# A change to a kernel

A Trainium2 kernel in raw Bass. Each change is traced through the code before it is run; then its result is given, and at the end why.

## The inputs

From the reference program:

~~~python
kernel_name = 'mk_flamingo_gated_d2_seqx_r8_0ed603'
~~~

The reference program's inputs, by name, type and shape:

~~~text
x: float32 [32, 64, 128]
ctx_1024: float32 [32, 64, 128]
mask_Bx1xS2_ik1: int32 [32, 1, 64]
g_xattn: float32 [2]
g_ffn: float32 [2]
L0_ffn_U1: float32 [128, 32]
L0_ffn_V1: float32 [32, 512]
L0_ffn_b1: float32 [512]
L0_ffn_U2: float32 [512, 32]
L0_ffn_V2: float32 [32, 128]
L0_ffn_b2: float32 [128]
L1_xattn_Wq: float32 [128, 128]
L1_xattn_bq: float32 [128]
L1_xattn_Wk: float32 [128, 128]
L1_xattn_bk: float32 [128]
L1_xattn_Wv: float32 [128, 128]
L1_xattn_bv: float32 [128]
L1_xattn_Wo: float32 [128, 128]
L1_xattn_bo: float32 [128]
L1_ffn_in_proj_w: float32 [384, 128]
L1_ffn_in_proj_b: float32 [384]
L1_ffn_out_proj_w: float32 [128, 128]
L1_ffn_out_proj_b: float32 [128]
L1_ffn_ln1_g: float32 [128]
L1_ffn_ln1_b: float32 [128]
L1_ffn_ln2_g: float32 [128]
L1_ffn_ln2_b: float32 [128]
L1_ffn_wg: float32 [128, 8]
L1_ffn_w1: float32 [8, 128, 512]
L1_ffn_b1: float32 [8, 512]
L1_ffn_w2: float32 [8, 512, 128]
L1_ffn_b2: float32 [8, 128]
~~~

## The kernel

This version passes the check below. Parts that the changes do not touch are left out, as marked.

~~~python
from contextlib import ExitStack
import concourse.bass as bass
from concourse import mybir
F32 = mybir.dt.float32
BF16 = mybir.dt.bfloat16
I32 = mybir.dt.int32
I16 = mybir.dt.int16
ALU = mybir.AluOpType
ACT = mybir.ActivationFunctionType
AX_X = mybir.AxisListType.X
P = 128
D = 128
NB, NS = 32, 64
T = NB * NS // P
G = 4
TG = T // G
# ... lines 17 to 19 left out
FC = 4
H0 = 16
HD0 = D // H0
H1, HD1 = 4, 32
L, N = 32, 64
E = 8
CAP = NB * NS // E
EPS = 1e-5
SCALE_A = 1.0 / 16.0 ** 0.5
KEEP_A = 1.0 / (1.0 - 0.1 / (128 * 256))
SCALE_C = float(HD0) ** -0.5
SCALE_D = float(HD1) ** -0.5
# ... lines 32 to 38 stand in the diff
J_WC = J_VT3 + 1
# ... lines 40 to 50 stand in the diff
        def sem(name):
            return ctx.enter_context(nc.semaphore(name))
        def row(v):
            return v.rearrange("(o n) -> o n", o=1)
        def spread(ap, k):
            return ap.unsqueeze(1).to_broadcast([P, k, ap.shape[1]])
        def along(ap, k):
            return ap.unsqueeze(len(ap.shape)).to_broadcast([*ap.shape, k])
        ps = ctx.enter_context(nc.psum_tensor("ps", [P, 8, 512], F32))
# ... lines 60 to 67 stand in the diff
        mv = sb("mv", [P, T, 2])
        veps = sb("veps", [P, T])
        rstd = sb("rstd", [P, T])
# ... lines 71 to 73 left out
        ctxv = sb("ctxv", [P, T, D])
        xnl = ctxv[:, :, :].rearrange("p t d -> p (t d)").rearrange("p (n l) -> p n l", l=L)
        hat = ctxv
# ... lines 77 to 82 left out
        wT = sb("wT", [P, 4, D])
        col = sb("col", [P, NCOLS])
# ... lines 85 to 87 left out
        ffi = sb("ffi", [R, P + FC * P])
        w1c = sb("w1c", [P, FC, P])
        v2 = ffw[:, 0, :]
        u2 = ffw[:, 1, :].rearrange("p (c r) -> p c r", c=FC)
# ... lines 92 to 98 stand in the diff
        w1T = sb("w1T", [P, E, FC, P + 1])
        wc = sb("wc", [P, E, D])
        wcT = sb("wcT", [P, E, P + 1])
        mb2s = sb("mb2s", [E, D])
        c8 = sb("c8", [E, D])
# ... lines 104 to 116 left out
        vd = x1
        oT = xT[:, :].rearrange("p (n l) -> p n l", l=L)
        pd = ctxT[:, :].rearrange("p (g r m) -> p g r m", g=G, m=L)
# ... lines 120 to 122 left out
        rsd = sb("rsd", [P, G, H1 * TG])
# ... lines 124 to 131 left out
        chosen = sb("chosen", [P, T, E], BF16)
# ... lines 133 to 135 left out
        gkT = sb("gkT", [P, P])
        c8blk = sb("c8blk", [P, TG, D])
        rep8 = sb("rep8", [E, T, E])
# ... lines 139 to 146 stand in the diff
        ld_ctx = [sem(f"ld_ctx{g}") for g in range(G)]
        ld_mask, ld_w, ld_col, ld_gate, ld_bo = (sem(n) for n in ("ld_mask", "ld_w", "ld_col", "ld_gate", "ld_bo"))
# ... lines 149 to 154 stand in the diff
            sem(n) for n in ("prep_filled", "prep_taken", "k_masked", "v_masked", "vo_ready", "c8_ready", "c8_filled"))
        gates_ready, bo_ready = sem("gates_ready"), sem("bo_ready")
        mbias_ready = sem("mbias_ready")
        dve_own = sem("dve_own")
        stats_ready, rstd_ready, norm_ready = (
            [sem(f"{n}{s}") for s in range(6)] for n in ("stats_ready", "rstd_ready", "norm_ready"))
        xT_filled, xT_ready = ([sem(f"{n}{s}") for s in range(4)] for n in ("xT_filled", "xT_ready"))
        vo_filled = sem("vo_filled")
        negmax_ready, prob_a, prob_c, shifted, exped, x1_ready, x3_ready = (
            sem(n) for n in ("negmax_ready", "prob_a", "prob_c", "shifted", "exped", "x1_ready", "x3_ready"))
        score_filled, probT_filled, probT_ready, pv_filled = (
            [sem(f"{n}{k}") for k in "ac"] for n in ("score_filled", "probT_filled", "probT_ready", "pv_filled"))
        w1_filled, w1_ready, low_out_filled, low_out_ready = (
            sem(n) for n in ("w1_filled", "w1_ready", "low_out_filled", "low_out_ready"))
        h_filled, h_ready, ffn_filled, xb2_ready = (
            sem(n) for n in ("h_filled", "h_ready", "ffn_filled", "xb2_ready"))
# ... lines 171 to 179 stand in the diff
            sem(n) for n in ("quad_ready", "rep_filled", "c8blk_ready", "gk_ready", "gkT_filled", "gkT_ready", "sum_ready"))
        hatT_filled, y1T_ready, lg_filled, lsh_ready, lexp_ready, chosen_ready, count_filled = (
            sem(n) for n in ("hatT_filled", "y1T_ready", "lg_filled", "lsh_ready", "lexp_ready",
                             "chosen_ready", "count_filled"))
        last_res_ready = sem("last_res_ready")
        odd_hat_ready = sem("odd_hat_ready")
        kept_ready, gate_ready, kept0_ready = (sem(n) for n in ("kept_ready", "gate_ready", "kept0_ready"))
        expert_filled, opened, selected, y1b_filled, xf_ready, res_ready = (
            sem(n) for n in ("expert_filled", "opened", "selected", "y1b_filled", "xf_ready", "res_ready"))
        def tiles(g):
            return range(g * TG, (g + 1) * TG)
# ... lines 191 to 198 stand in the diff
            c = (batch // 8 * TG + batch % 4) * P + batch % 8 // 4 * KEYS
            return slice(c, c + KEYS)
        def slot(t):
            return t // TG * TG + t % 2 * 2 + t % TG // 2
# ... lines 203 to 209 stand in the diff
                sp.dma_start(ctxv[:, grp(g), :], ctxt[:, grp(g), :]).then_inc(ld_ctx[g], 16)
            def load_ctxT(g):
                sp.dma_start(ctxT[:, g * GT:(g + 1) * GT], ctx_cols[:, g * GT:(g + 1) * GT]).then_inc(ld_ctxT[g], 16)
# ... lines 213 to 215 left out
            sp.dma_start(wT[:, :, :], xattn_w).then_inc(ld_w, 16)
            sp.dma_start(mrow[:, :], mask.rearrange("b o s -> o (b s)")).then_inc(ld_mask, 16)
# ... lines 218 to 226 left out
            sp.dma_start(ffi[:, :], ffn_in).then_inc(ld_inner, 16)
            sp.dma_start(ffw[:, :, :], ffn_w).then_inc(ld_ffn, 16)
            sp.dma_start(b2g[:, :], row(b2).to_broadcast([P, D])).then_inc(ld_b2, 16)
            sp.dma_start(bo16[:, :], row(bo).to_broadcast([P, D])).then_inc(ld_bo, 16)
# ... lines 231 to 247 stand in the diff
            def after(ins):
                own[0] += 1
                ins.then_inc(pool_own, 1)
                pool.wait_ge(pool_own, own[0])
            nc.gpsimd.memset(minus_half[:, :], -0.5)
            after(nc.gpsimd.memset(ident[:, :], 0.0))
            nc.gpsimd.affine_select(out=ident[:, :], in_=ident[:, :], compare_op=ALU.not_equal, fill=1.0,
                                    base=0, pattern=[[-1, P]], channel_multiplier=1).then_inc(ident_ready, 1)
            nc.gpsimd.memset(ones[:, :], 1.0).then_inc(ident_ready, 1)
            def rsqrt(s, g):
# ... lines 258 to 260 left out
            def rsqrt_shift(s, g):
# ... lines 262 to 264 left out
                nc.gpsimd.tensor_scalar(nmr[:, grp(g)], mrstd[:, grp(g)], -1.0, None, ALU.mult).then_inc(rstd_ready[s], 1)
            def mask_heads(buf, jobs, g):
                pool.wait_ge(prep_taken, jobs[g] + 1)
                v = buf[:, g * GT:(g + 1) * GT].rearrange("p (r h) -> p r h", h=H0)
                nc.gpsimd.tensor_tensor(v, v, spread(head_mask[:, :], GT // H0), ALU.mult).then_inc(
                    v_masked if jobs is J_VT else k_masked, 1)
            def add_b2(g):
                pool.wait_ge(x1_ready, g + 1)
# ... lines 273 to 287 stand in the diff
            after(nc.gpsimd.affine_select(out=head_mask[:, :], in_=head_mask[:, :], compare_op=ALU.is_ge, fill=0.0,
                                          base=HD0 - 1, pattern=[[HD0, H0]], channel_multiplier=-1))
            rsqrt(A, 0)
            rsqrt(A, 1)
            mask_heads(vmT, J_VT, 0)
            rsqrt(A, 2)
            rsqrt(A, 3)
# ... lines 295 to 301 left out
            nc.gpsimd.tensor_scalar(bo16[:, :], bo16[:, :], 1.0 / H0, None, ALU.mult).then_inc(bo_ready, 1)
# ... lines 303 to 313 left out
            rsqrt(C, 1)
            mask_heads(vmT, J_VT, 2)
            rsqrt(C, 2)
            pool.wait_ge(low_out_filled, G)
# ... lines 318 to 324 stand in the diff
            zero_keys(3)
            mask_heads(vmT, J_VT, 3)
            rsqrt(SA, 0)
# ... lines 328 to 353 stand in the diff
                    rsqrt_shift(LN2, g + 1)
                pool.wait_ge(norm_ready[LN2], g + 1)
                after(nc.gpsimd.tensor_tensor(hat[:, grp(g), :], hat[:, grp(g), :], spread(l2gb[:, :], TG), ALU.mult))
                nc.gpsimd.tensor_tensor(res[:, grp(g), :], hat[:, grp(g), :], xf[:, grp(g), :],
                                        ALU.add).then_inc(res_ready, 1)
            rsqrt(LN2, G - 1)
        @block.scalar
        def _(act):
            def take(j, dst, src, **kw):
                act.wait_ge(prep_filled, j + 1)
                fn = ACT.Identity if kw else ACT.Copy
                nc.scalar.activation(dst, src, fn, **kw).then_inc(prep_taken, 1)
# ... lines 366 to 377 left out
            def normalise(s, g, src, dst):
                act.wait_ge(rstd_ready[s], g + 1)
                for t in tiles(g):
                    ins = nc.scalar.activation(dst[:, t, :], src[:, t, :], ACT.Identity,
                                               bias=nmr[:, t:t + 1], scale=rstd[:, t:t + 1])
                ins.then_inc(norm_ready[s], 1)
# ... lines 384 to 386 left out
            def take_xT_by_n(g):
                act.wait_ge(xT_filled[SA], g + 1)
                nc.scalar.activation(xnl[:, :, 8 * g:8 * g + 8].rearrange("p n l -> p l n"),
                                     ps[:, g, :].rearrange("p (l n) -> p l n", n=N), ACT.Copy).then_inc(xT_ready[SA], 1)
# ... lines 391 to 403 left out
            def gelu(g, c):
                act.wait_ge(h_filled, g * FC + c + 1)
                nc.scalar.activation(hT[:, c, g * GT:(g + 1) * GT], ps[:, 4 + c % 2, :], ACT.Gelu_apprx_tanh,
                                     bias=col[:, FB1 + c:FB1 + c + 1], scale=1.0).then_inc(h_ready, 1)
# ... lines 408 to 418 left out
            def take_qc(g):
                act.wait_ge(qc_filled, g + 1)
                nc.scalar.activation(qcT[:, g * GT:(g + 1) * GT], ps[:, g, :], ACT.Identity,
                                     bias=col[:, BQ:BQ + 1], scale=1.0).then_inc(qc_ready, 1)
            def take_queries(g):
                act.wait_ge(qd_filled, g + 1)
                act.wait_ge(norm_ready[C], G)
                nc.scalar.activation(qdT[:, :, 8 * g:8 * g + 8], ps[:, g, :].rearrange("p (n l) -> p n l", n=N),
                                     ACT.Identity, bias=col[:, IPB:IPB + 1], scale=1.0).then_inc(qd_ready, 1)
            def take_key_blocks(g):
                act.wait_ge(kd_filled, g + 1)
                act.wait_ge(kblk_zero, FC)
                for h in range(H1 if g < 2 else 2):
                    hs = slice(HD1 * h, HD1 * h + HD1)
                    ins = nc.scalar.activation(kblk[hs, :, h, 8 * g:8 * g + 8],
                                               ps[hs, 7, :].rearrange("p (n l) -> p n l", n=N),
                                               ACT.Identity, bias=col[hs, IPB + 1:IPB + 2], scale=1.0)
# ... lines 436 to 442 stand in the diff
                ins.then_inc(od_ready, 1)
            def take_hatT(g):
                act.wait_ge(hatT_filled, g + 1)
                nc.scalar.activation(y1T[:, g * GT:(g + 1) * GT], ps[:, g, :], ACT.Identity,
                                     bias=col[:, L1B:L1B + 1], scale=col[:, L1G:L1G + 1]).then_inc(y1T_ready, 1)
            nc.scalar.dma_start(gates_in[:, :], gates4.rearrange("(o n) -> o n", o=1).to_broadcast([P, 4])).then_inc(ld_gate, 16)
            nc.scalar.dma_start(col[:, :], cols).then_inc(ld_col, 16)
            act.wait_ge(ld_gate, 16)
            nc.scalar.activation(gates[:, :], gates_in[:, :], ACT.Tanh).then_inc(gates_ready, 1)
            act.wait_ge(ld_col, 16)
# ... lines 453 to 528 left out
            def take_values(g):
                act.wait_ge(vd_filled, (1, 3, 2, 4)[g])
                nc.scalar.activation(vd[:, grp(g), :], ps[:, 4 + g, :].rearrange("p (i n) -> p i n", n=D),
                                     ACT.Copy).then_inc(vd_rest_ready, 1)
            def exp_d(g):
                act.wait_ge(sd_shifted, g + 1)
                v = pd[:, g, :, :]
                nc.scalar.activation(v, v, ACT.Exp, scale=SCALE_D).then_inc(sd_exped, 1)
            take_values(2)
            exp_d(0)
            exp_d(1)
# ... lines 540 to 554 stand in the diff
            act.wait_ge(quad_ready, 1)
            act.wait_ge(rep_filled, 1)
            for j in range(TG):
# ... lines 558 to 578 left out
        def _(pe):
            def mm(o, lhsT, rhs, start=True, stop=True):
                return nc.tensor.matmul(o, lhsT, rhs, start=start, stop=stop)
# ... lines 582 to 587 left out
            def x_transposes(s, g):
                pe.wait_ge(norm_ready[s], g + 1)
                transpose4(ps[:, g, :], lambda i: xn[:, g * TG + i, :]).then_inc(xT_filled[s], 1)
# ... lines 591 to 597 left out
            def prob_values(k, g):
# ... lines 599 to 603 left out
                else:
# ... lines 605 to 607 left out
                    if g > 0:
                        pe.wait_ge(x3_ready, g)
# ... lines 610 to 618 left out
            def wc_half(j, i):
                o = job(J_WC + j)
                pe.wait_ge(ld_w2, 16)
                pe.wait_ge(ld_w1, 16)
                e = W1_ORDER[2 * j + i]
                for c in range(FC):
                    ins = mm(o[:, i * (P + 1):(i + 1) * (P + 1)], w2s[:, e, c, :], w1T[:, e, c, :],
                             start=(c == 0), stop=(c == FC - 1))
                if i == 1:
                    ins.then_inc(prep_filled, 1)
            def back_job(j):
                o = job(J_BACK + j)
                if j > 0:
                    pe.wait_ge(prep_taken, J_WC + 4)
                transpose4(o, lambda i: wcT[:, W1_ORDER[4 * j + i], 0:P]).then_inc(prep_filled, 1)
            def kt_job(g):
                pe.wait_ge(ld_ctxT[g], 16)
                mm(job(J_KT[g]), wT[:, 0, :], ctxT[:, g * GT:(g + 1) * GT]).then_inc(prep_filled, 1)
            def vt_job(g):
                mm(job(J_VT[g]), wT[:, 1, :], ctxT[:, g * GT:(g + 1) * GT]).then_inc(prep_filled, 1)
# ... lines 639 to 666 left out
            def hidden(g, c):
                pe.wait_ge(w1_ready, 1)
                pe.wait_ge(xT_ready[B], g + 1)
                mm(ps[:, 4 + c % 2, :], w1c[:, c, :], xT[:, g * GT:(g + 1) * GT]).then_inc(h_filled, 1)
            def inner_weights(b):
                mm(ps[:, b, :], ffi[:, 0:P], ffi[:, P:P + FC * P]).then_inc(w1_filled, 1)
# ... lines 673 to 728 left out
            pe.wait_ge(prep_taken, 6)
# ... lines 730 to 790 left out
            pe.wait_ge(prep_taken, 8)
# ... lines 792 to 810 left out
            pe.wait_ge(prep_taken, J_WC + 1)
# ... lines 812 to 826 left out
            def self_values(g):
# ... lines 828 to 831 left out
                ins.then_inc(vd_filled, 1)
            pe.wait_ge(prep_taken, J_WC + 2)
            self_values(0)
            pe.wait_ge(x3_ready, G)
# ... lines 836 to 838 left out
            def head_scores(g):
                for i in range(TG):
                    for k in range(4):
                        n = 4 * (g * TG + i) + k
                        ins = mm(ps[L * k:L * k + L, g, i * P:(i + 1) * P], qdT[:, n, :],
                                 kblk[:, n, :, :].rearrange("p h m -> p (h m)"))
                ins.then_inc(sd_filled, 1)
            def head_values(g):
                pe.wait_ge(pdT_ready, g + 1)
# ... lines 848 to 864 stand in the diff
            pe.wait_ge(prep_taken, J_WC + 3)
            self_values(1)
# ... lines 867 to 891 stand in the diff
                elif before >= 0:
                    pe.wait_ge(selected, selected_by(*divmod(before, E)))
                for t in range(TG):
                    c = g * GT + t * P
                    ins = mm(ps[:, RING[i % len(RING)], t * P:(t + 1) * P], y1T[:, c:c + P], wc[:, e, :])
                ins.then_inc(expert_filled, 1)
            def logits(g):
                pe.wait_ge(y1T_ready, g + 1)
                for t in tiles(g):
                    ins = mm(ps[:, 4, t * E:(t + 1) * E], y1T[:, t * P:(t + 1) * P], wgs[:, :])
                return ins
            def hat_transposes(g):
                if g < 2:
                    pe.wait_ge(norm_ready[LN1], g + 1)
# ... lines 906 to 933 stand in the diff
                if g > 1:
                    pe.wait_ge(sum_ready, g - 1)
                rows = slice(TG * E * g, TG * E * (g + 1))
                mm(ps[:, y1b_bank(g), :], gkT[rows, :], c8blk[rows, :, :].rearrange("p i d -> p (i d)"), stop=False)
                for i, t in enumerate(tiles(g)):
# ... lines 939 to 945 stand in the diff
                    nc.tensor.transpose(ps[:, 4, 2 * P:3 * P], gk[:, :, :].rearrange("p t e -> p (t e)"),
                                        ident[:, :]).then_inc(gkT_filled, 1)
                if i == 7:
# ... lines 949 to 952 left out
        def _(dve):
            own = [0]
            def mark(ins):
                own[0] += 1
                ins.then_inc(dve_own, 1)
            def settle():
                dve.wait_ge(dve_own, own[0])
            def statistics(s, g, src):
                for t in tiles(g):
                    ins = nc.vector.bn_stats(stats[:, t, :], src[:, t, :])
                mark(ins)
                settle()
                for t in tiles(g):
                    ins = nc.vector.bn_aggr(mv[:, t, :], stats[:, t, :])
                mark(ins)
                settle()
                nc.vector.tensor_scalar(veps[:, grp(g)], mv[:, grp(g), 1], EPS, None, ALU.add).then_inc(stats_ready[s], 1)
            def normalise(s, g, src, dst, ready=None):
                dve.wait_ge(rstd_ready[s], g + 1)
                for t in tiles(g):
                    ins = nc.vector.tensor_scalar(dst[:, t, :], src[:, t, :], mv[:, t, 0:1], rstd[:, t:t + 1],
                                                  ALU.subtract, ALU.mult)
                ins.then_inc(ready or norm_ready[s], 1)
# ... lines 976 to 986 left out
            def take_key_blocks(g):
                dve.wait_ge(kd_filled, g + 1)
                dve.wait_ge(kblk_zero, FC)
# ... lines 990 to 995 left out
            def row_maxima(g):
                dve.wait_ge(score_filled[0], g + 1)
                mark(nc.vector.tensor_reduce(mx[:, grp(g), 0], ps[:, g, 0:TG * KEYS].rearrange("p (t k) -> p t k", k=KEYS),
                                             axis=AX_X, op=ALU.max))
                settle()
                nc.vector.tensor_scalar(negmax[:, grp(g)], mx[:, grp(g), 0], -SCALE_A, None,
                                        ALU.mult).then_inc(negmax_ready, 1)
# ... lines 1003 to 1016 left out
            def take_vo(g):
                dve.wait_ge(vo_filled, g + 1)
                dve.wait_ge(bo_ready, 1)
                nc.vector.tensor_tensor(vo[:, grp(g), :], ps[:, 7, :].rearrange("p (t n) -> p t n", n=D),
                                        spread(bo16[:, :], TG), ALU.add).then_inc(vo_ready, 1)
# ... lines 1022 to 1026 left out
            def shift_scores(g):
                dve.wait_ge(score_filled[1], g + 1)
                s = ps[:, g, 0:TG * KEYS]
                mark(nc.vector.tensor_reduce(mx[:, grp(g), :], s.rearrange("p (t j h) -> p t h j", h=H0, j=KEYS // H0),
                                             axis=AX_X, op=ALU.max))
                settle()
                nc.vector.tensor_tensor(prob[:, grp(g), :].rearrange("p t (j h) -> p t j h", h=H0),
                                        s.rearrange("p (t j h) -> p t j h", h=H0, j=KEYS // H0),
                                        over_keys(mx[:, grp(g), :]), ALU.subtract).then_inc(shifted, 1)
            def over_keys(v):
                return v.unsqueeze(2).to_broadcast([P, TG, KEYS // H0, H0])
            def weigh_scores(g):
                dve.wait_ge(exped, g + 1)
                mark(nc.vector.tensor_reduce(ssum[:, grp(g), :], prob[:, grp(g), :].rearrange("p t (j h) -> p t h j", h=H0),
                                             axis=AX_X, op=ALU.add))
# ... lines 1042 to 1045 left out
                nc.vector.tensor_tensor(v, v, over_keys(rsum[:, grp(g), :]), ALU.mult).then_inc(prob_c, 1)
            def residual_c(g):
# ... lines 1048 to 1052 left out
                ins.then_inc(x3_ready, 1)
# ... lines 1054 to 1118 left out
            dve.wait_ge(x3_ready, 1)
# ... lines 1120 to 1125 left out
            dve.wait_ge(x3_ready, 2)
# ... lines 1127 to 1132 left out
            dve.wait_ge(x3_ready, 3)
            statistics(SA, 2, x3)
            residual_c(3)
            dve.wait_ge(x3_ready, 4)
            statistics(SA, 3, x3)
            normalise(SA, 2, x3, xn)
# ... lines 1139 to 1145 stand in the diff
                                                                                  n=D)).then_inc(vd_ready, 1)
            def shift_heads(g):
                dve.wait_ge(sd_filled, g + 1)
                s = ps[:, g, :].rearrange("p (r m) -> p r m", m=L)
                mark(nc.vector.tensor_reduce(mxd[:, g, :], s, axis=AX_X, op=ALU.max))
                settle()
                nc.vector.tensor_tensor(pd[:, g, :, :], s, along(mxd[:, g, :], L), ALU.subtract).then_inc(sd_shifted, 1)
            def sum_heads(g):
                dve.wait_ge(sd_exped, g + 1)
                mark(nc.vector.tensor_reduce(sumd[:, g, :], pd[:, g, :, :], axis=AX_X, op=ALU.add))
                settle()
                nc.vector.reciprocal(rsd[:, g, :], sumd[:, g, :]).then_inc(rsd_ready, 1)
            def transpose_heads(g):
                nc.vector.transpose(pdT[:, g, :, :].rearrange("p r m -> p (r m)"),
                                    pd[:, g, :, :].rearrange("p r m -> p (r m)")).then_inc(pdT_ready, 1)
# ... lines 1161 to 1166 left out
            dve.wait_ge(sd_weighed, 1)
# ... lines 1168 to 1170 left out
            dve.wait_ge(sd_weighed, 2)
            transpose_heads(1)
            sum_heads(3)
            dve.wait_ge(rsd_ready, G)
            mark(nc.vector.tensor_tensor(pd[:, 3, :, :], pd[:, 3, :, :], along(rsd[:, 3, :], L), ALU.mult))
            dve.wait_ge(sd_weighed, 3)
            transpose_heads(2)
            settle()
            transpose_heads(3)
            def take_heads(g):
                dve.wait_ge(od_filled, g + 1)
                for h in range(2, H1):
                    hs = slice(HD1 * h, HD1 * h + HD1)
# ... lines 1184 to 1202 stand in the diff
            dve.wait_ge(lg_filled, 1)
            l8 = ps[:, 4, 0:T * E].rearrange("p (t e) -> p t e", e=E)
            mark(nc.vector.tensor_reduce(lmax[:, :], l8, axis=AX_X, op=ALU.max))
            settle()
            nc.vector.tensor_tensor(lsh[:, :, :], l8, along(lmax[:, :], E), ALU.subtract).then_inc(lsh_ready, 1)
            dve.wait_ge(moe_const, 5)
            dve.wait_ge(lsh_ready, 1)
            mark(nc.vector.scalar_tensor_tensor(ranked[:, :, :], lsh[:, :, :], 0.0, spread(rank8[:, :], T),
                                                ALU.is_equal, ALU.mult))
            settle()
            mark(nc.vector.tensor_reduce(best[:, :], ranked[:, :, :], axis=AX_X, op=ALU.max))
# ... lines 1214 to 1219 stand in the diff
            nc.vector.reciprocal(gate[:, :], lsum[:, :]).then_inc(gate_ready, 1)
            dve.wait_ge(count_filled, 1)
            dve.wait_ge(chosen_ready, 1)
            nc.vector.scalar_tensor_tensor(kept[:, :, :].rearrange("p t e -> p (t e)"), ps[:, 4, T * E:2 * T * E], float(CAP) + 0.5,
                                           chosen[:, :, :].rearrange("p t e -> p (t e)"), ALU.is_le,
                                           ALU.mult).then_inc(kept_ready, 1)
# ... lines 1226 to 1228 left out
            nc.vector.tensor_tensor(gk[:, :, :], kept[:, :, :], along(gate[:, :], E), ALU.mult).then_inc(gk_ready, 1)
            def select(i):
# ... lines 1231 to 1234 left out
                for half in range(2):
# ... lines 1236 to 1238 left out
                    nc.vector.copy_predicated(acc[:, t:t + 2, :], along(kept[:, t:t + 2, e].bitcast(I16), D),
                                              ps[:, RING[i % len(RING)], half * 2 * P:(half + 1) * 2 * P].rearrange(
                                                  "p (t n) -> p t n", n=D)).then_inc(selected, 1)
# ... lines 1242 to 1259 left out
            dve.wait_ge(moe_const, 1)
# ... lines 1261 to 1267 left out
            for t in tiles(g):
                ins = nc.vector.scalar_tensor_tensor(res[:, t, :], hat[:, t, :], rstd[:, t:t + 1], xf[:, t, :],
                                                     ALU.mult, ALU.add)
            ins.then_inc(last_res_ready, 1)
def arranged(inputs):
    import numpy as np
    a = {k: np.asarray(v) for k, v in inputs.items()}
    ctx = a["ctx_1024"]
    ctx_cols = ctx.reshape(G, 2, TG, NS, D).transpose(4, 0, 2, 1, 3).reshape(D, NB * NS)
# ... lines 1277 to 1283 stand in the diff
    w1 = a["L1_ffn_w1"].reshape(E, D, FC, P).transpose(3, 0, 2, 1)
    w1b = np.concatenate([w1, a["L1_ffn_b1"].reshape(E, FC, P, 1).transpose(2, 0, 1, 3)], axis=3)
    w2 = a["L1_ffn_w2"].reshape(E, FC, P, D).transpose(2, 0, 1, 3)
    x_rows = a["x"].reshape(T, P, D).transpose(1, 0, 2)
    ctx_rows = ctx.reshape(G, 2, TG, NS, D).transpose(1, 3, 0, 2, 4).reshape(P, T, D)
    return [("x", x_rows), ("ctx", ctx_rows), ("ctx_cols", ctx_cols), ("mask", a["mask_Bx1xS2_ik1"]),
# ... lines 1290 to 1296 stand in the diff
    import numpy as np
    import concourse.bacc as bacc
    from concourse.bass_utils import run_bass_kernel_spmd
    nc = bacc.Bacc("TRN2", target_bir_lowering=False, num_devices=1)
    arrays, args = {}, []
    for name, a in arranged(inputs):
# ... lines 1303 to 1308 stand in the diff
    return r.results[0]["out"]
~~~

## The check

Each version is built for the chip and then run in the instruction-level simulator with its race detector on. The run must end, and the outputs must be finite and agree with the reference within bounds. A version can fail by a data race, a semaphore race, a deadlock, NaN or inf, wrong values, a read of memory that it has not written, or a refusal by the build. The simulator fills memory that was never written with NaN and refuses most reads of bytes that still belong to an earlier tile.

## Change 1, to the kernel above

~~~diff
--- before.py
+++ after.py
@@ -32,7 +32,8 @@
 MASKED = -1e30
 A, B, C, SA, LN1, LN2 = range(6)
 BQ, BK, BV, IPB, L1G, L1B, FB1 = 0, 1, 2, 3, 6, 7, 8
-NCOLS = FB1 + FC
+OPB = FB1 + FC
+NCOLS = OPB + 1
 J_KT0, J_VT0, J_KT1, J_VT1, J_KT2, J_VT2, J_KT3, J_VT3 = range(8)
 J_KT = (J_KT0, J_KT1, J_KT2, J_KT3)
 J_VT = (J_VT0, J_VT1, J_VT2, J_VT3)
@@ -40,11 +41,11 @@
 J_BACK = J_WC + 4
 W1_ORDER = [0, 1, 2, 3, 4, 5, 6, 7]
 RING = (6, 7, 0, 1, 2, 3)
-JOB_BANK = (5, 4, 7, 4, 7, 5, 7, 5, 5, 4, 5, 0, 1, 7)
+JOB_BANK = (5, 4, 7, 4, 7, 5, 7, 5, 5, 4, 5, 3, 2, 3)
 def selected_by(g, e, half=1):
     return 2 * (g * (E - 1) + e - 1) + half + 1
 def program(nc, x, ctxt, ctx_cols, mask, gates4, ffn_in, ffn_w, b2,
-            xattn_w, bo, self_w, cols, ipb, opb, ln1g, ln1b, ln2g, ln2b, wg, w1b, w2, mb2, out):
+            xattn_w, bo, self_w, cols, ipb, ln1g, ln1b, ln2g, ln2b, wg, w1b, w2, mb2, x3_rows, out):
     with ExitStack() as ctx:
         def sb(name, shape, dt=F32):
             return ctx.enter_context(nc.sbuf_tensor(name, shape, dt))
@@ -60,8 +61,8 @@
         x0, x1, x2, x3 = (sb(f"x{i}", [P, T, D]) for i in range(4))
         xb2 = x0
         xn = sb("xn", [P, T, D])
-        xr = x2
-        xf = x3
+        xr = x0
+        xf = x2
         res = xn
         xT = sb("xT", [P, T * P])
         stats = sb("stats", [P, T, 6])
@@ -92,7 +93,6 @@
         low_out = [sb(f"low_out{i}", [P, GT]) for i in range(2)]
         b2g = sb("b2g", [P, D])
         ipT = sb("ipT", [P, 4, D])
-        obb = sb("obb", [P, D])
         l1gb, l1bb, l2gb, l2bb = (sb(n, [P, D]) for n in ("l1gb", "l1bb", "l2gb", "l2bb"))
         wgs = sb("wgs", [P, E])
         w2s = sb("w2s", [P, E, FC, D])
@@ -139,8 +139,8 @@
         quad = sb("quad", [P, TG])
         acc = vmT[:, :].rearrange("p (t n) -> p t n", n=D)
         ident = sb("ident", [P, P])
-        identb = sb("identb", [P, P], BF16)
-        tri = sb("tri", [P, P], BF16)
+        later, same, upto = (sb(n, [P, P], BF16) for n in ("later", "same", "upto"))
+        total = sb("total", [P, E], BF16)
         ones = sb("ones", [P, P], BF16)
         ld_ctxT = [sem(f"ld_ctxT{g}") for g in range(G)]
         ld_x = [sem(f"ld_x{g}") for g in range(G)]
@@ -149,6 +149,8 @@
         ld_ffn, ld_b2, ld_ip, ld_bc, ld_moe = (sem(n) for n in ("ld_ffn", "ld_b2", "ld_ip", "ld_bc", "ld_moe"))
         ld_w1, ld_w2, ld_inner = sem("ld_w1"), sem("ld_w2"), sem("ld_inner")
         stored = sem("stored")
+        x3_stored, x3_back = sem("x3_stored"), sem("x3_back")
+        tot_ready = sem("tot_ready")
         pool_own = sem("pool_own")
         ident_ready, moe_const = sem("ident_ready"), sem("moe_const")
         prep_filled, prep_taken, k_masked, v_masked, vo_ready, c8_ready, c8_filled = (
@@ -171,9 +173,9 @@
         qc_filled, qc_ready = sem("qc_filled"), sem("qc_ready")
         qd_filled, qd_ready, kd_filled, kd_ready, vd_filled, vd_ready = (
             sem(n) for n in ("qd_filled", "qd_ready", "kd_filled", "kd_ready", "vd_filled", "vd_ready"))
-        sd_filled, sd_shifted, sd_exped, pdT_ready, od_filled, od_ready, op_filled, xr_ready = (
+        sd_filled, sd_shifted, sd_exped, pdT_ready, od_filled, od_ready, op_filled, base_ready = (
             sem(n) for n in ("sd_filled", "sd_shifted", "sd_exped", "pdT_ready", "od_filled", "od_ready",
-                             "op_filled", "xr_ready"))
+                             "op_filled", "base_ready"))
         kblk_zero, vd_rest_ready, rsd_ready, sd_weighed, kd_half_ready, od_half_ready = (
             sem(n) for n in ("kblk_zero", "vd_rest_ready", "rsd_ready", "sd_weighed", "kd_half_ready", "od_half_ready"))
         quad_ready, rep_filled, c8blk_ready, gk_ready, gkT_filled, gkT_ready, sum_ready = (
@@ -191,8 +193,10 @@
         def grp(g):
             return slice(g * TG, (g + 1) * TG)
         def head_out(g, h):
-            b = 4 - g % 2 * 4
-            return ps[HD1 * h:HD1 * h + HD1, b:b + 4, :].rearrange("p k (q r l) -> p k q r l", q=TG, r=H1)[:, :, :, h, :]
+            return ps[HD1 * h:HD1 * h + HD1, 4:8, :].rearrange("p k (q r l) -> p k q r l", q=TG, r=H1)[:, :, :, h, :]
+        op_rows = ps[:, 0:G, :].rearrange("p g (t n) -> p (g t) n", n=D)
+        def seqs(buf, j):
+            return buf[:, 4 * j:4 * j + 4, :].rearrange("p n l -> p (n l)")
         def y1b_bank(g):
             return 5 - g % 2
         def key_cols(batch):
@@ -203,7 +207,8 @@
         block = ctx.enter_context(nc.Block())
         @block.sync
         def _(sp):
-            ov = out.rearrange("(t b) s d -> (b s) t d", b=2)
+            ov = out.rearrange("l (j k) d -> k l j d", k=4)
+            rv = x3_rows.rearrange("l (j k) d -> k l j d", k=4)
             def load_x(g):
                 sp.dma_start(x0[:, grp(g), :], x[:, grp(g), :]).then_inc(ld_x[g], 16)
             def load_ctx(g):
@@ -231,17 +236,25 @@
             sp.dma_start(ipT[:, :, :], self_w).then_inc(ld_ip, 16)
             sp.dma_start(w1T[:, :, :, :], w1b).then_inc(ld_w1, 16)
             sp.dma_start(w2s[:, :, :, :], w2).then_inc(ld_w2, 16)
-            for dst, v in ((obb, opb), (l1gb, ln1g), (l1bb, ln1b), (l2gb, ln2g), (l2bb, ln2b)):
+            for dst, v in ((l1gb, ln1g), (l1bb, ln1b), (l2gb, ln2g), (l2bb, ln2b)):
                 sp.dma_start(dst[:, :], row(v).to_broadcast([P, D])).then_inc(ld_bc, 16)
             sp.dma_start(wgs[:, :], wg).then_inc(ld_moe, 16)
             sp.dma_start(mb2s[:, :], mb2).then_inc(ld_moe, 16)
+            for g in range(G):
+                sp.wait_ge(x3_ready, g + 1)
+                sp.dma_start(x3_rows.rearrange("(t b) s d -> (b s) t d", b=2)[:, grp(g), :],
+                             x3[:, grp(g), :]).then_inc(x3_stored, 16)
+            sp.wait_ge(x3_stored, 16 * G)
+            for k in range(4):
+                sp.dma_start(x2[L * k:L * k + L, :, :], rv[k]).then_inc(x3_back, 16)
             for g in range(G):
                 if g < G - 1:
                     sp.wait_ge(res_ready, g + 1)
                 else:
                     sp.wait_ge(last_res_ready, 1)
-                sp.dma_start(ov[:, grp(g), :], res[:, grp(g), :]).then_inc(stored, 16)
-            sp.wait_ge(stored, 16 * G)
+                for k in range(4):
+                    sp.dma_start(ov[k][:, grp(g), :], res[L * k:L * k + L, grp(g), :]).then_inc(stored, 16)
+            sp.wait_ge(stored, 16 * 4 * G)
         @block.gpsimd
         def _(pool):
             own = [0]
@@ -273,15 +286,18 @@
                 nc.gpsimd.tensor_tensor(xb2[:, grp(g), :], x1[:, grp(g), :], spread(b2g[:, :], TG),
                                         ALU.add).then_inc(xb2_ready, 1)
             def final_base(g):
-                pool.wait_ge(norm_ready[SA], g + 1)
-                nc.gpsimd.tensor_tensor(xf[:, grp(g), :], x3[:, grp(g), :], spread(l2bb[:, :], TG),
+                nc.gpsimd.tensor_tensor(xf[:, grp(g), :], x2[:, grp(g), :], spread(l2bb[:, :], TG),
                                         ALU.add).then_inc(xf_ready, 1)
             def zero_keys(c):
                 nc.gpsimd.memset(hT[:, c, :], 0.0).then_inc(kblk_zero, 1)
-            def self_base(g):
-                pool.wait_ge(norm_ready[SA], g + 1)
-                nc.gpsimd.tensor_tensor(xr[:, grp(g), :], xn[:, grp(g), :], spread(obb[:, :], TG),
-                                        ALU.add).then_inc(xr_ready, 1)
+            def heads_base(g):
+                pool.wait_ge(vd_filled, G)
+                v = xnl[:, 16 * g:16 * g + 16, :]
+                nc.gpsimd.tensor_scalar(v, v, col[:, OPB:OPB + 1], None, ALU.add).then_inc(base_ready, 1)
+            def weigh_heads(g):
+                pool.wait_ge(rsd_ready, g + 1)
+                nc.gpsimd.tensor_tensor(pd[:, g, :, :], pd[:, g, :, :], along(rsd[:, g, :], L),
+                                        ALU.mult).then_inc(sd_weighed, 1)
             after(nc.gpsimd.memset(head_mask[:, :], 1.0))
             after(nc.gpsimd.affine_select(out=head_mask[:, :], in_=head_mask[:, :], compare_op=ALU.is_ge, fill=0.0,
                                           base=0, pattern=[[-HD0, H0]], channel_multiplier=1))
@@ -318,7 +334,7 @@
             zero_keys(0)
             zero_keys(1)
             rsqrt(C, 3)
-            pool.wait_ge(ld_bc, 16 * 5)
+            pool.wait_ge(ld_bc, 16 * 4)
             nc.gpsimd.tensor_scalar(l2gb[:, :], l2gb[:, :], gates[:, 3:4], None, ALU.mult).then_inc(moe_const, 1)
             after(nc.gpsimd.tensor_scalar(l2bb[:, :], l2bb[:, :], gates[:, 3:4], None, ALU.mult))
             zero_keys(2)
@@ -328,26 +344,37 @@
             rsqrt(SA, 1)
             rsqrt(SA, 2)
             rsqrt(SA, 3)
-            nc.gpsimd.tensor_copy(identb[:, :], ident[:, :]).then_inc(moe_const, 1)
-            nc.gpsimd.affine_select(out=tri[:, :], in_=ones[:, :], compare_op=ALU.is_ge, fill=0.0, base=0,
-                                    pattern=[[1, P]], channel_multiplier=-1).then_inc(moe_const, 1)
+            after(nc.gpsimd.memset(same[:, :], 0.0))
+            after(nc.gpsimd.memset(later[:, :], 0.0))
+            for k in range(4):
+                after(nc.gpsimd.affine_select(out=same[:, :], in_=same[:, :], compare_op=ALU.not_equal, fill=1.0,
+                                              base=-L * k, pattern=[[0, 4], [-1, L]], channel_multiplier=1))
+            nc.gpsimd.affine_select(out=upto[:, :], in_=same[:, :], compare_op=ALU.is_ge, fill=0.0, base=L - 1,
+                                    pattern=[[L, 4], [0, L]], channel_multiplier=-1).then_inc(moe_const, 1)
+            for k in reversed(range(4)):
+                after(nc.gpsimd.affine_select(out=later[:, :], in_=later[:, :], compare_op=ALU.is_ge, fill=1.0,
+                                              base=-L * k, pattern=[[0, 4], [-1, L]], channel_multiplier=1))
+                after(nc.gpsimd.affine_select(out=later[:, :], in_=later[:, :], compare_op=ALU.is_ge, fill=0.0,
+                                              base=-L * k, pattern=[[0, 4], [0, L]], channel_multiplier=1))
+            nc.gpsimd.sem_inc(moe_const, 1)
             nc.gpsimd.iota(rank8[:, :], pattern=[[-1, E]], base=E, channel_multiplier=0,
                            allow_small_or_imprecise_dtypes=True).then_inc(moe_const, 1)
             after(nc.gpsimd.memset(rep8[:, :, :], 0.0))
             nc.gpsimd.affine_select(out=rep8[:, :, :], in_=rep8[:, :, :], compare_op=ALU.not_equal, fill=1.0, base=0,
                                     pattern=[[0, T], [-1, E]], channel_multiplier=1).then_inc(moe_const, 1)
-            pool.wait_ge(norm_ready[SA], G)
+            pool.wait_ge(ld_col, 16)
+            weigh_heads(0)
+            heads_base(0)
+            weigh_heads(1)
+            heads_base(1)
+            weigh_heads(2)
+            heads_base(2)
+            heads_base(3)
             for g in range(G):
-                self_base(g)
-            for g in range(G - 1):
-                pool.wait_ge(rsd_ready, g + 1)
-                nc.gpsimd.tensor_tensor(pd[:, g, :, :], pd[:, g, :, :], along(rsd[:, g, :], L),
-                                        ALU.mult).then_inc(sd_weighed, 1)
-            pool.wait_ge(pdT_ready, G)
+                (rsqrt_shift if g < 2 else rsqrt)(LN1, g)
+            pool.wait_ge(x3_back, 16 * 4)
             for g in range(G):
                 final_base(g)
-            for g in range(G):
-                (rsqrt_shift if g < 2 else rsqrt)(LN1, g)
             rsqrt_shift(LN2, 0)
             for g in range(G - 1):
                 if g + 1 < G - 1:
@@ -436,7 +463,7 @@
                 ins.then_inc(kd_ready, 1)
             def take_heads(g):
                 act.wait_ge(od_filled, g + 1)
-                for h in range(H1 if g < 2 else 2):
+                for h in range(H1 if g == 0 else 2):
                     hs = slice(HD1 * h, HD1 * h + HD1)
                     ins = nc.scalar.activation(oT[hs, 16 * g:16 * g + 16, :].rearrange("p (q k) l -> p k q l", k=4),
                                                head_out(g, h), ACT.Identity, bias=col[hs, IPB + 2:IPB + 3], scale=1.0)
@@ -540,15 +567,17 @@
             take_values(1)
             take_values(3)
             exp_d(2)
+            exp_d(3)
+            take_heads(0)
             take_wc(3)
             take_back(0)
-            exp_d(3)
-            for g in range(G):
-                take_heads(g)
-            normalise(LN1, 0, xr, hat)
+            take_heads(1)
             take_back(1)
+            take_heads(2)
+            normalise(LN1, 0, op_rows, hat)
+            take_heads(3)
             take_hatT(0)
-            normalise(LN1, 1, xr, hat)
+            normalise(LN1, 1, op_rows, hat)
             take_hatT(1)
             take_hatT(2)
             take_hatT(3)
@@ -848,17 +877,27 @@
                 if g == 0:
                     pe.wait_ge(vd_ready, 1)
                     pe.wait_ge(vd_rest_ready, G - 1)
-                elif g == 1:
-                    pe.wait_ge(sd_shifted, G)
-                    pe.wait_ge(prep_taken, J_BACK + 1)
                 else:
-                    pe.wait_ge(od_ready, g - 1)
+                    pe.wait_ge(od_ready, g)
+                if g > 1:
+                    pe.wait_ge(od_half_ready, g - 1)
                 for i in range(TG):
                     for k in range(4):
                         ks = slice(L * k, L * k + L)
-                        ins = mm(ps[:, 4 - g % 2 * 4 + k, i * P:(i + 1) * P], vd[ks, g * TG + i, :],
+                        ins = mm(ps[:, 4 + k, i * P:(i + 1) * P], vd[ks, g * TG + i, :],
                                  pdT[ks, g, H1 * i:H1 * i + H1, :].rearrange("p h l -> p (h l)"))
                 ins.then_inc(od_filled, 1)
+            def output_rows(g):
+                pe.wait_ge(od_ready, g + 1)
+                if g > 0:
+                    pe.wait_ge(od_half_ready, g)
+                for i in range(TG):
+                    mm(ps[:, g, i * P:(i + 1) * P], seqs(oT, g * TG + i), ipT[:, 3, :], start=(i == 0), stop=False)
+                pe.wait_ge(base_ready, g + 1)
+                for i in range(TG):
+                    ins = nc.tensor.matmul(ps[:, g, i * P:(i + 1) * P], seqs(xnl, g * TG + i), ident[:, :],
+                                           start=False, stop=(i == TG - 1), is_transpose=True)
+                ins.then_inc(op_filled, 1)
             pe.wait_ge(qd_ready, G)
             head_scores(0)
             head_scores(1)
@@ -867,25 +906,11 @@
             self_values(3)
             head_scores(2)
             head_scores(3)
-            pe.wait_ge(sd_shifted, 2)
-            wc_half(3, 0)
-            wc_half(3, 1)
-            back_job(0)
-            for g in range(G):
-                head_values(g)
-            pe.wait_ge(od_ready, G)
-            pe.wait_ge(od_half_ready, 2)
-            for g in range(G):
-                for i in range(TG):
-                    t = g * TG + i
-                    for b in range(2):
-                        ins = mm(ps[64 * b:64 * b + 64, g, i * P:(i + 1) * P], oT[:, :, 2 * t + b], ipT[:, 3, :])
-                ins.then_inc(op_filled, 1)
             pe.wait_ge(ld_moe, 16 * 2)
             pe.wait_ge(ld_w2, 16)
             def expert(i):
                 g, e = divmod(i, E)
-                pe.wait_ge(y1T_ready, G if i == 5 else g + 1)
+                pe.wait_ge(y1T_ready, i - 1 if 2 <= i < len(RING) else g + 1)
                 before = i - len(RING)
                 if before >= 0 and before % E == 0:
                     pe.wait_ge(opened, before // E + 1)
@@ -906,28 +931,44 @@
                 else:
                     pe.wait_ge(odd_hat_ready, g - 1)
                 transpose4(ps[:, g, :], lambda i: hat[:, g * TG + i, :]).then_inc(hatT_filled, 1)
+            pe.wait_ge(sd_shifted, G)
+            wc_half(3, 0)
+            head_values(0)
+            wc_half(3, 1)
+            back_job(0)
+            head_values(1)
+            output_rows(0)
             back_job(1)
+            head_values(2)
+            output_rows(1)
+            head_values(3)
+            output_rows(2)
             hat_transposes(0)
+            pe.wait_ge(prep_taken, J_BACK + 2)
+            output_rows(3)
             nc.tensor.transpose(ps[0:E, 5, 0:P], wcT[:, :, P], ident[:, :]).then_inc(c8_filled, 1)
             expert(0)
+            logits(0)
             hat_transposes(1)
-            logits(0)
+            expert(1)
+            logits(1)
             hat_transposes(2)
-            logits(1)
+            expert(2)
+            logits(2)
             hat_transposes(3)
-            logits(2)
+            expert(3)
             logits(3).then_inc(lg_filled, 1)
             pe.wait_ge(moe_const, 5)
             pe.wait_ge(c8_ready, 1)
             mm(ps[:, 5, P:2 * P], rep8[:, :, :].rearrange("e t f -> e (t f)"), c8[:, :]).then_inc(rep_filled, 1)
-            pe.wait_ge(prep_taken, J_BACK + 2)
-            expert(1)
+            expert(4)
             pe.wait_ge(chosen_ready, 1)
-            mm(ps[:, 4, T * E:2 * T * E], tri[:, :], chosen[:, :, :].rearrange("p t e -> p (t e)"), stop=False)
+            mm(ps[:, 4, T * E:2 * T * E], upto[:, :], chosen[:, :, :].rearrange("p t e -> p (t e)"), stop=False)
             for t in range(T - 1):
-                ins = mm(ps[:, 4, (T + t + 1) * E:2 * T * E], ones[:, :], spread(chosen[:, t, :], T - 1 - t),
-                         start=False, stop=(t == T - 2))
-            ins.then_inc(count_filled, 1)
+                mm(ps[:, 4, (T + t + 1) * E:2 * T * E], same[:, :], spread(chosen[:, t, :], T - 1 - t),
+                   start=False, stop=False)
+            pe.wait_ge(tot_ready, 1)
+            mm(ps[:, 4, T * E:2 * T * E], later[:, :], spread(total[:, :], T), start=False).then_inc(count_filled, 1)
             def base_rows(g):
                 pe.wait_ge(gkT_ready, 1)
                 pe.wait_ge(c8blk_ready, 1)
@@ -939,7 +980,7 @@
                     ins = nc.tensor.matmul(ps[:, y1b_bank(g), i * P:(i + 1) * P], y1T[:, t * P:(t + 1) * P], ident[:, :],
                                            start=False, stop=(i == TG - 1), is_transpose=True)
                 ins.then_inc(y1b_filled, 1)
-            for i in range(2, G * E):
+            for i in range(5, G * E):
                 expert(i)
                 if i == 5:
                     pe.wait_ge(gk_ready, 1)
@@ -1139,7 +1180,7 @@
             normalise(SA, 3, x3, xn)
             take_key_blocks(2)
             take_key_blocks(3)
-            dve.wait_ge(ld_bc, 16 * 5)
+            dve.wait_ge(ld_bc, 16 * 4)
             def take_values(g):
                 dve.wait_ge(vd_filled, g + 1)
                 nc.vector.tensor_copy(vd[:, grp(g), :], ps[:, 4 + g, :].rearrange("p (i n) -> p i n",
@@ -1184,19 +1225,20 @@
                     ins = nc.vector.tensor_scalar(oT[hs, 16 * g:16 * g + 16, :].rearrange("p (q k) l -> p k q l", k=4),
                                                   head_out(g, h), col[hs, IPB + 2:IPB + 3], None, ALU.add)
                 ins.then_inc(od_half_ready, 1)
-            take_heads(2)
-            take_heads(3)
             nc.vector.tensor_reduce(quad[:, :], head_mask[:, :].rearrange("p (q j) -> p j q", j=TG), axis=AX_X,
                                     op=ALU.add).then_inc(quad_ready, 1)
-            for g in range(G):
+            def output_statistics(g):
                 dve.wait_ge(op_filled, g + 1)
-                dve.wait_ge(xr_ready, g + 1)
-                mark(nc.vector.tensor_tensor(xr[:, grp(g), :], ps[:, g, :].rearrange("p (t n) -> p t n", n=D),
-                                             xr[:, grp(g), :], ALU.add))
-                settle()
-                statistics(LN1, g, xr)
-            for g in (2, 3):
-                normalise(LN1, g, xr, hat, odd_hat_ready)
+                statistics(LN1, g, op_rows)
+            take_heads(1)
+            output_statistics(0)
+            take_heads(2)
+            output_statistics(1)
+            take_heads(3)
+            output_statistics(2)
+            output_statistics(3)
+            normalise(LN1, 2, op_rows, hat, odd_hat_ready)
+            normalise(LN1, 3, op_rows, hat, odd_hat_ready)
             dve.wait_ge(c8_filled, 1)
             dve.wait_ge(ld_moe, 16 * 2)
             nc.vector.tensor_tensor(c8[:, :], ps[0:E, 5, 0:P], mb2s[:, :], ALU.add).then_inc(c8_ready, 1)
@@ -1214,6 +1256,9 @@
             settle()
             nc.vector.tensor_tensor(chosen[:, :, :], ranked[:, :, :], along(best[:, :], E),
                                     ALU.is_equal).then_inc(chosen_ready, 1)
+            dve.wait_ge(chosen_ready, 1)
+            nc.vector.tensor_reduce(total[:, :], chosen[:, :, :].rearrange("p t e -> p e t"), axis=AX_X,
+                                    op=ALU.add).then_inc(tot_ready, 1)
             dve.wait_ge(lexp_ready, 1)
             mark(nc.vector.tensor_reduce(lsum[:, :], lexp[:, :, :], axis=AX_X, op=ALU.add))
             settle()
@@ -1277,7 +1322,8 @@
     xattn_w = np.stack([a[f"L1_xattn_W{k}"].T for k in "kvqo"], axis=1)
     self_w = np.stack([*(w.T for w in a["L1_ffn_in_proj_w"].reshape(3, D, D)), a["L1_ffn_out_proj_w"].T], axis=1)
     cols = np.stack([a["L1_xattn_bq"], a["L1_xattn_bk"], a["L1_xattn_bv"], *a["L1_ffn_in_proj_b"].reshape(3, D),
-                     a["L1_ffn_ln1_g"], a["L1_ffn_ln1_b"], *a["L0_ffn_b1"].reshape(FC, P)], axis=1)
+                     a["L1_ffn_ln1_g"], a["L1_ffn_ln1_b"], *a["L0_ffn_b1"].reshape(FC, P),
+                     a["L1_ffn_out_proj_b"]], axis=1)
     ffn_in = np.concatenate([a["L0_ffn_U1"].T, a["L0_ffn_V1"]], axis=1)
     ffn_w = np.stack([np.tile(a["L0_ffn_V2"], (FC, 1)),
                       a["L0_ffn_U2"].reshape(FC, P, R).transpose(1, 0, 2).reshape(P, FC * R)], axis=1)
@@ -1290,7 +1336,7 @@
             ("gates", np.concatenate([a["g_xattn"], a["g_ffn"]])),
             ("ffn_in", ffn_in), ("ffn_w", ffn_w), ("b2", a["L0_ffn_b2"]), ("xattn_w", xattn_w), ("bo", a["L1_xattn_bo"]), ("self_w", self_w), ("cols", cols),
             ("ipb", a["L1_ffn_in_proj_b"]),
-            ("opb", a["L1_ffn_out_proj_b"]), ("ln1g", a["L1_ffn_ln1_g"]), ("ln1b", a["L1_ffn_ln1_b"]),
+            ("ln1g", a["L1_ffn_ln1_g"]), ("ln1b", a["L1_ffn_ln1_b"]),
             ("ln2g", a["L1_ffn_ln2_g"]), ("ln2b", a["L1_ffn_ln2_b"]), ("wg", a["L1_ffn_wg"]),
             ("w1b", w1b), ("w2", w2), ("mb2", a["L1_ffn_b2"])]
 def kernel(**inputs):
@@ -1303,6 +1349,7 @@
         a = np.ascontiguousarray(a)
         arrays[f"in_{name}"] = a
         args.append(nc.dram_tensor(f"in_{name}", a.shape, mybir.dt.from_np(a.dtype), kind="ExternalInput").ap())
+    args.append(nc.dram_tensor("x3_rows", (NB, NS, D), F32, kind="Internal").ap())
     args.append(nc.dram_tensor("out", (NB, NS, D), F32, kind="ExternalOutput").ap())
     program(nc, *args)
     r = run_bass_kernel_spmd(nc, [arrays], core_ids=[0])
~~~

### Trace

1. Hunks in order.
 - Constants: column OPB = 12, NCOLS = 13. JOB_BANK entries 11, 12, 13 become 3, 2, 3. `opb` is dropped and DRAM `x3_rows` added.
 - Buffers: xr = x0, xf = x2; obb, identb and tri go; later, same, upto and total (bf16) come. Semaphores x3_stored, x3_back, tot_ready and base_ready are added.
 - `head_out` always uses banks 4-7. `op_rows` views banks 0-3, and `seqs` is new.
 - SP: x3 makes a DRAM round trip into x2; output goes out by k, and stored counts to 256.
 - Pool: final_base reads x2; heads_base and weigh_heads are new; masks are rebuilt; LN1 rsqrt moves up.
 - ACT, PE and DVE: heads, output projection, LN1 and experts are interleaved. The count uses upto, same and later. Host columns change.

2. Row layout. `seqs(oT, j)` takes n = 4j..4j+3 and all 32 l, so the output partition is 32k+l and the tile is j. `rv` and `ov` use "l (j k) d -> k l j d", and x2[32k:32k+32, j, :] receives row l, n = 4j+k. First j = 0, k = 0 gives n = 0; middle j = 7, k = 2 gives n = 30; last j = 15, k = 3 gives n = 63. Residual, matmul rows and store agree.

3. DRAM round trip. Can x2 be overwritten early, or x3_rows read early? Each store waits for x3_ready g+1. The loads wait `x3_stored, 16 * G` = 64, the sum of all four DMAs, so no partial count can pass. Stage C reads x2 upstream of x3, and x3_ready 4 closes the last group. Pool waits x3_back 64 before reading. The visible lines no longer write x3. The output wait is 16 stores x 16 = 256, which matches `16 * 4 * G`.

4. Jobs in banks 3, 2, 3. `sd_shifted, G` precedes wc_half(3,0), so DVE has finished the scores in banks 0-3. Both wc(3) halves use bank 3; back_job(0) uses bank 2; back_job(1) waits prep_taken 12, which frees bank 3. Does output_rows(2) overwrite bank 2 before take_back(0)? It waits od_ready 3, and ACT runs take_back(0) before take_heads(1) and (2). The Trainium skill calls ScalarE's queue strict FIFO. output_rows(3) follows the explicit prep_taken 14.

5. Banks 4-7. head_values(0) waits for all value copies. head_values(1) waits od_ready 1, and ACT takes all four heads for g = 0. head_values(2) waits od_ready 2 and od_half_ready 1; head_values(3) waits 3 and 2. ACT reads partitions 0-63 while DVE reads 64-127: different quadrants of the same banks, which the Trainium skill's PSUM page permits. expert(0) and c8 come after output_rows(3), which waits 4 and 3.

6. Accumulation. In output_rows, i = 0 starts the bank and i = 1..3 use start=False on disjoint columns, so cleared bits make them overwrite. The four fp32 transposes then add, in the pattern base_rows already uses. The upto matmul starts the count in columns 128-255 of bank 4, clearing the logits' bits; DVE has read the logits before chosen_ready.

7. heads_base aliasing. xnl and hat share ctxv. Could adding OPB disturb values or keys? It waits vd_filled 4, after self_values(3), and earlier PE reads precede that. Tile j of xnl occupies columns 128j..128j+127, exactly hat tile j. hat group g is written only after statistics on op_filled g+1, hence after output_rows(g) has read it. col is covered by `pool.wait_ge(ld_col, 16)`.

8. Cycle check. DVE needs sd_weighed 1, then 2. Pool gives 1, then heads_base(0) needs vd_filled 4, which PE reaches before head_scores(2). In the tail: take_heads(0) lets head_values(1) go; take_heads(1) on both engines lets 2 go; take_heads(2) lets 3 go. ACT's normalise(LN1,0) needs op_filled 1, DVE's statistics(LN1,0), which follows its take_heads(1), and Pool. After it take_heads(3) gives od_ready 4 for output_rows(3). LN1 rsqrt precedes the x3_back wait, and x3_back needs nothing from LN1. No cycle appears.

9. LN1 and experts. hat_transposes(0) and (1) wait ACT's norm_ready for banks 0 and 1; 2 and 3 wait odd_hat_ready 1 and 2. Experts 2, 3, 4, 5 reuse banks 0, 1, 2, 3 and wait y1T_ready 1, 2, 3, 4, which matches take_hatT order. Expert 1 uses bank 7, already empty. take_hatT(0) may overlap output_rows(3), but it reads bank 0 and writes y1T, while output_rows(3) writes bank 3 and reads oT and xnl.

10. Masks. same is 1 where p = 32k+l', so equal l. upto keeps 31+32k'-p >= 0, so source k <= k'. later, k = 3 first: p < 96+l' becomes 1, then p < 96 becomes 0; the last pass k = 0 fills p < l'. Result: source l < output l. Token order is 64l + 4j + k, so later·total + same over earlier j + upto gives the inclusive rank. Counts per partition are at most 16, exact in bf16. Each in-place select is followed by `after`. moe_const reaches 1 (l2gb), 2 (upto), 3 (sem_inc behind the last pool_own wait), 4, 5.

11. Total. `dve.wait_ge(chosen_ready, 1)` precedes the reduce, and tot_ready precedes the later matmul. The reduce adds into a BF16 output, whose other visible add reductions write fp32 tiles. Does the build refuse it as low-precision accumulation? The Trainium skill does not say. No `allow_low_precision` is printed, and a permission could stand in the left-out lines. This stays open. The 2-D pattern `[[0, 4], [-1, L]]` on a flat 128-column operand has matching element counts.

12. Removed names. identb, tri, obb and xr_ready have no printed user after the change. SBUF growth is small: 800 bytes in, obb, identb and tri out.

13. Weighing. Ordering, banks, masks and counts all close. The riskiest new access to shared memory is output_rows(2) on bank 2, closed by `pe.wait_ge(od_ready, g + 1)` behind take_back(0). The remaining doubt is a build refusal of the bf16 add reduction, which the printed lines do not establish. The forecast is a pass, with H as the main alternative.

Verdict before the run: it passes the check (chance of passing: 60 in 100).

### Result

The version was refused by the build.

~~~text
ValueError: Not accumulating in float32! This might be a precision bug. Fix or silence `with nc.allow_low_precision(reason=...):`
  line 1354, in kernel: program(nc, *args)
  line 993, in program: @block.vector
  line 1260, in _: nc.vector.tensor_reduce(total[:, :], chosen[:, :, :].rearrange("p t e -> p e t"), axis=AX_X,
~~~

## Trying a fix

Step 11 left this doubt open. The message's line 1260 is its `nc.vector.tensor_reduce` with `ALU.add` into the BF16 `total`; lines 993 and 1354 are only callers. The sum needs an F32 tile, then a settled copy into `total` carrying `tot_ready`. No other printed add reduction writes BF16.

~~~diff
--- before.py
+++ after.py
@@ -142,4 +142,5 @@
         later, same, upto = (sb(n, [P, P], BF16) for n in ("later", "same", "upto"))
         total = sb("total", [P, E], BF16)
+        total32 = sb("total32", [P, E])
         ones = sb("ones", [P, P], BF16)
         ld_ctxT = [sem(f"ld_ctxT{g}") for g in range(G)]
@@ -1258,6 +1259,8 @@
                                     ALU.is_equal).then_inc(chosen_ready, 1)
             dve.wait_ge(chosen_ready, 1)
-            nc.vector.tensor_reduce(total[:, :], chosen[:, :, :].rearrange("p t e -> p e t"), axis=AX_X,
-                                    op=ALU.add).then_inc(tot_ready, 1)
+            mark(nc.vector.tensor_reduce(total32[:, :], chosen[:, :, :].rearrange("p t e -> p e t"), axis=AX_X,
+                                         op=ALU.add))
+            settle()
+            nc.vector.tensor_copy(total[:, :], total32[:, :]).then_inc(tot_ready, 1)
             dve.wait_ge(lexp_ready, 1)
             mark(nc.vector.tensor_reduce(lsum[:, :], lexp[:, :, :], axis=AX_X, op=ALU.add))
~~~

The reduction now accumulates into F32, and `settle()` orders the copy behind it. Counts up to 16 convert exactly to bf16, and PE still waits for one `tot_ready`. The new tile adds 32 bytes per partition, less than the change freed. No wait on another engine is added. The main risk is a race or wrong value elsewhere, since the refusal came before any simulation of the rearranged kernel. Chance of passing: 77 in 100.

The patched version passed the check.

The run confirms that an F32 reduction copied into `total` gets past the build and gives accepted results; it was not run on a chip. It cures the fault and keeps the whole change, giving up 32 bytes and adding one copy with one needed wait. "No other printed add reduction writes BF16" is established only for `quad`: the declarations of `ssum`, `sumd` and `lsum` are left out, so F32 is only likely there.

## Why change 1 failed

The rule that decides comes from the builder's message: an add reduction must accumulate in float32, unless it stands under `nc.allow_low_precision(reason=...)`. The exact condition that the builder tests is not printed; likely it is the output's dtype. Before the change no such reduction was needed: matmuls with `tri` and `ones` formed the whole count, accumulating in the F32 tensor `ps`.

On a chip. The build refuses this version, so no program exists and nothing reaches a chip.

The trace in hindsight. Step 11 went wrong in its treatment of the finding. It named the instruction, the BF16 output and the low-precision question, then left the matter open because "a permission could stand in the left-out lines". Step 13 turned that into a forecast of a pass.

The printed code leaned the other way. The check's failure list includes a refusal by the build. The new `tensor_reduce` stands at the same indentation as the `dve.wait_ge(chosen_ready, 1)` above it, so no local `with` encloses it. Only a permission entered earlier, on `ctx` for instance, could have stood in the left-out lines, and the refusal shows that none was in force. The other printed add reductions give no precedent for a BF16 destination: `quad` is F32 by the default of `sb`, and the declarations of `ssum`, `sumd` and `lsum` are not printed.

Step 12 also miscounted. The new masks, `total` and the extra `col` column take 768 + 16 + 4 = 788 bytes per partition, while `obb`, `identb` and `tri` free 1024, so space shrinks by 236 bytes instead of growing. With `total32` the patched version still uses 204 bytes less than the kernel before the change.

To carry over. When a change adds an add reduction, read the declared dtype of its output. If it is BF16 and no `allow_low_precision` encloses the call, expect this builder to refuse it, even where the sums are small exact integers. Reducing into an F32 tile and copying the settled result to BF16 meets the rule.
